# A change to a kernel

A Trainium2 kernel in raw Bass. Each change is traced through the code before it is run; then its result is given, and at the end why.

## The inputs

The reference program's inputs, by name, type and shape:

~~~text
r_dense: float32 [512, 128]
ids: int32 [512, 26]
tbl_0: float32 [1250, 128]
tbl_1: float32 [12500, 128]
tbl_2: float32 [125000, 128]
tbl_3: float32 [1000, 128]
tbl_4: float32 [1250, 128]
tbl_5: float32 [12500, 128]
tbl_6: float32 [1250, 128]
tbl_7: float32 [12500, 128]
tbl_8: float32 [1000, 128]
tbl_9: float32 [1000, 128]
tbl_10: float32 [12500, 128]
tbl_11: float32 [1000, 128]
tbl_12: float32 [12500, 128]
tbl_13: float32 [1000, 128]
tbl_14: float32 [1250, 128]
tbl_15: float32 [1250, 128]
tbl_16: float32 [1250, 128]
tbl_17: float32 [12500, 128]
tbl_18: float32 [1000, 128]
tbl_19: float32 [1250, 128]
tbl_20: float32 [12500, 128]
tbl_21: float32 [1250, 128]
tbl_22: float32 [1250, 128]
tbl_23: float32 [1250, 128]
tbl_24: float32 [12500, 128]
tbl_25: float32 [1250, 128]
W_top1: float32 [479, 512]
b_top1: float32 [512]
W_top2: float32 [512, 256]
b_top2: float32 [256]
W_top3: float32 [256, 1]
~~~

## The kernel

This version passes the check below. Parts that the changes do not touch are left out, as marked.

~~~python
import numpy as np
import concourse.bass as bass
from concourse import mybir
from contextlib import ExitStack
P = 128
B = 512
D = 128
TILES = B // P
ROWS = [1250, 12500, 125000, 1000, 1250, 12500, 1250, 12500, 1000, 1000, 12500, 1000, 12500,
        1000, 1250, 1250, 1250, 12500, 1000, 1250, 12500, 1250, 1250, 1250, 12500, 1250]
TABLES = len(ROWS)
FEATURES = TABLES + 1
HIDDEN1, HIDDEN2 = 512, 256
N1 = HIDDEN1 // P
SELECT_PARTS = 125
SELECTED_COUNT = 13
SELECTED = sorted((f for f in range(TABLES) if ROWS[f] <= 1250), key=lambda f: ROWS[f])[:SELECTED_COUNT]
GATHERED = [f for f in range(TABLES) if f not in SELECTED]
PLACES = [ROWS[f] // SELECT_PARTS for f in SELECTED]
MAX_PLACES = max(PLACES)
CHUNK0 = [sum(PLACES[:k]) for k in range(SELECTED_COUNT + 1)]
ROW0_AT = {n: at for at, n in enumerate(sorted(set(PLACES)))}
GROUP = 4
GROUPS = -(-len(GATHERED) // GROUP)
SLOTS = 32
SLOT_FEATURE = [f + 1 for f in GATHERED] + [f + 1 for f in SELECTED] + [0]
DENSE_SLOT = FEATURES - 1
SELECT_SLOT0 = len(GATHERED)
MOVING = FEATURES - 1
FOUR = P // SLOTS
BATCH = 8
BATCHES = P // (BATCH * FOUR)
TWO = 2
PAIR_COLUMNS = TWO * MOVING
GRAM_BANKS = 4
assert BATCH * PAIR_COLUMNS <= 512
HALF = SLOTS // 2
WIDE = MOVING - HALF + 1
NARROW = HALF - 1
TAIL_COLUMNS = HALF - WIDE
BIAS_AT = WIDE * SLOTS
PACKED = 3 * P
assert BIAS_AT < PACKED and TAIL_COLUMNS * (TAIL_COLUMNS + 1) // 2 <= HALF
def packed_at(j):
    if j >= HALF:
        return SLOTS * (j - HALF)
    if j > TAIL_COLUMNS:
        w = HALF - j
        return SLOTS * w + HALF + w
    return HALF + j * (j - 1) // 2
PAIR_CHUNKS = PACKED // P
DENSE_CHUNK = PAIR_CHUNKS
CHUNKS1 = PAIR_CHUNKS + 1
WARM_UP_PRODUCTS = 3, 2
ONEHOTS = 12
IDS_BUFFERS = 3
SPREAD_FIRST = 3
PART_BUFFERS = 3
AHEAD = 2
RAW_BUFFERS = 3
WEIGHT_LOADS = 3
W1_HALVES = 1, 0
WEIGHT_COLS = CHUNKS1 * HIDDEN1 // 2
LOADS = SELECTED_COUNT + WEIGHT_LOADS
EARLY = 2 * P
LATE_PARTS = 2
ROWS_BEHIND = 2
DIRECT = 2
PAIR_TILES = 2
LAST = TILES - 1
PAIRS = TILES // PAIR_TILES
SAMPLES = PAIR_TILES * P
BANKS1 = 2
BLOCKS = N1 // BANKS1
N2 = HIDDEN2 // P
assert BLOCKS * SAMPLES == 512 and N2 == 2
def raw_landed_at(n):
    return sum(32 if m < SELECTED_COUNT else 16 for m in range(n % RAW_BUFFERS, n + 1, RAW_BUFFERS))
def behind_pe(gather):
    return min(12 * gather // 5 - 12, CHUNK0[-1])
def late_places(part):
    return range(PLACES[-1] * part // LATE_PARTS, PLACES[-1] * (part + 1) // LATE_PARTS)
def schedule():
    order = [("keep_warm", WARM_UP_PRODUCTS[0])] + [("spread_ids", k) for k in range(SPREAD_FIRST)]
    order.append(("keep_warm", WARM_UP_PRODUCTS[1]))
    for k in range(SELECTED_COUNT):
        if k == 4:
            order.append(("dense_high", 0))
        order += [("select", k), ("rows", 1 if k >= ROWS_BEHIND else 0)]
    P0, P1, P2, P3 = ([("products", BATCHES * t + n) for n in range(BATCHES)] for t in range(TILES))
    row = ("rows", 1)
    order += [
        ("weights_in", 0), ("dense_low", 0),
        ("select_late", 0), P0[0], row, ("weights_in", 1),
        ("select_late", 1), P0[1], row,
        P0[2], P0[3], ("pack", 0), P1[0], row,
        P1[1], ("pack_act", 0), ("weights_in", 2), P1[2],
        P1[3], ("pack", 1), ("pairsT", 0), row,
        P2[0], ("pack_act", 1), P2[1], ("dense", 0), ("pairsT", 1),
        P2[2], ("layer1", 0), row,
        P2[3], ("pack", 2),
        P3[0], ("pack_act", 2), P3[1], ("dense", 1), ("pairsT", 2),
        P3[2], P3[3], ("pack", 3), ("pack_act", 3), ("layer2", 0),
        ("pairsT", 3), ("scores", 0), ("layer1", 1), ("layer2", 1), ("scores", 1),
    ]
    group = 0
    for step, n in order:
        if step == "rows":
            for group in range(group, group + n):
                yield step, group
            group += n > 0
        else:
            yield step, n
SCHEDULE = list(schedule())
assert [n for step, n in SCHEDULE if step == "rows"] == list(range(GROUPS * TILES))
def build(nc, idx, ids_by_table, dense_t, tables, w1, w2, b2, w3, out):
    fp32, fp32r, i32 = mybir.dt.float32, mybir.dt.float32r, mybir.dt.int32
    ALU, ACT = mybir.AluOpType, mybir.ActivationFunctionType
    with ExitStack() as ctx:
        def sb(name, shape, dt=fp32):
            return ctx.enter_context(nc.sbuf_tensor(name, shape, dt))
        def sem(name):
            return ctx.enter_context(nc.semaphore(name))
        idx_sb = sb("idx_sb", [P, TILES, TABLES], i32)
        ids_rel = sb("ids_rel", [P, IDS_BUFFERS, B])
        minus_row0 = sb("minus_row0", [P, len(ROW0_AT)])
# ... lines 127 to 129 left out
        table_h = sb("table_h", [P, PART_BUFFERS, MAX_PLACES, D], fp32r)
        table_l = sb("table_l", [P, PART_BUFFERS, MAX_PLACES, D], fp32r)
        onehot = sb("onehot", [P, ONEHOTS, B], fp32r)
# ... lines 133 to 139 left out
        ids_16_stored = nc.dram_tensor("ids_16_stored", (SELECTED_COUNT, B), mybir.dt.int16).ap()
        ids_all = sb("ids_all", [P, IDS_BUFFERS, B], mybir.dt.int16)
        ids_rows = sb("ids_rows", [SELECTED_COUNT, B], i32)
        ids_rows_r = sb("ids_rows_r", [P, B], fp32r)
        ones_at = sb("ones_at", [P, SELECTED_COUNT], fp32r)
# ... lines 145 to 150 left out
        w2_h, w2_l = (onehot[:, at:at + N1 // 2, :].rearrange("p c (u n) -> p (c u) n", n=HIDDEN2)
                      for at in (0, N1 // 2))
        h1T_h, h1T_l = (onehot[:, at:at + N1 // 2, :].rearrange("p c (u n) -> p (c u) n", n=SAMPLES)
                        for at in (N1, N1 + N1 // 2))
        b2_w3 = sb("b2_w3", [P, 2, N2])
        h2T = sb("h2T", [P, N2, SAMPLES])
        y_row = sb("y_row", [1, B])
        sums = ctx.enter_context(nc.psum_tensor("sums", [P, 2, 512], fp32))
        rowsT = ctx.enter_context(nc.psum_tensor("rowsT", [P, GROUP, P], fp32))
        mlpT = ctx.enter_context(nc.psum_tensor("mlpT", [P, 512], fp32))
        gram = ctx.enter_context(nc.psum_tensor("gram", [P, GRAM_BANKS, 512], fp32))
        idx_landed = sem("idx_landed")
        ids_rows_landed = sem("ids_rows_landed")
# ... lines 164 to 169 left out
        ids_spread = sem("ids_spread")
# ... lines 171 to 178 left out
        row0_ready = sem("row0_ready")
        ids_rel_done = sem("ids_rel_done")
# ... lines 181 to 183 left out
        load_low = sem("load_low")
        dense_copied = sem("dense_copied")
        dense_high = sem("dense_high")
        dense_low = sem("dense_low")
        onehot_built = sem("onehot_built")
        chunk_selected = sem("chunk_selected")
        late_selected = sem("late_selected")
        late_copied = sem("late_copied")
        selected_copied = sem("selected_copied")
        rows_turned = sem("rows_turned")
        rows_copied = sem("rows_copied")
        products_done = sem("products_done")
        low_quadrants_copied = sem("low_quadrants_copied")
        high_quadrants_copied = sem("high_quadrants_copied")
# ... lines 198 to 209 left out
        h2_by_dve = sem("h2_by_dve")
        y_summed = sem("y_summed")
        y_done = sem("y_done")
        stored = [sem(f"stored{t}") for t in range(PAIRS)]
        def slot_view(slot, samples=slice(0, B)):
            return featT[:, samples.start // P:samples.stop // P, :, :, slot].rearrange("p t g b -> p t b g")
        def by_sample(x):
            return x.rearrange("p (t b g) -> p t b g", b=FOUR, g=P // FOUR)
        def group_slots(m):
            return range(GROUP * (m % GROUPS), min(GROUP * (m % GROUPS) + GROUP, len(GATHERED)))
        def high_low(n):
            if n < SELECTED_COUNT:
                first = DIRECT if n == 0 else 0
                return [x[0:SELECT_PARTS, n % PART_BUFFERS, first:PLACES[n], :].rearrange("p r d -> p (r d)")
                        for x in (table_h, table_l)] + [SELECT_PARTS, first * D, PLACES[n] * D]
            n -= SELECTED_COUNT
            if n < 2:
                half = slice(W1_HALVES[n] * CHUNKS1 // 2, (W1_HALVES[n] + 1) * CHUNKS1 // 2)
                return [x[:, half, :].rearrange("p c n -> p (c n)") for x in (w1_h, w1_l)] + [P, 0, WEIGHT_COLS]
            return [x.rearrange("p c n -> p (c n)") for x in (w2_h, w2_l)] + [P, 0, N1 * HIDDEN2]
        def pairsT(t):
            bank = mlpT[:, 0:PACKED] if t < LAST else gram[:, 0, 0:PACKED]
            return bank.rearrange("p (c b) -> p c b", b=P)
        def pairs_of(x, t):
            return x[:, :, P * (t % PAIR_TILES):P * (t % PAIR_TILES + 1)]
        def hidden1(g):
            return [x[:, BLOCKS * g:BLOCKS * (g + 1), :].rearrange("p c b -> p (c b)") for x in (h1T_h, h1T_l)]
        def hidden2(o):
            return (rowsT[:, 0:SAMPLES // P, :].rearrange("p f b -> p (f b)"), mlpT[:, 0:SAMPLES])[o]
        score = rowsT[0:1, 0:SAMPLES // P, :].rearrange("p f b -> p (f b)")
        def table_parts(n, first=0, end=MAX_PLACES):
            cols = slice(first * D, min(end, PLACES[n]) * D)
            src = tables[SELECTED[n]].rearrange("(p r) d -> p (r d)", r=PLACES[n])
            return [(raw[lo:hi, n % RAW_BUFFERS, cols], src[lo:hi, cols]) for lo, hi in ((0, 112), (112, SELECT_PARTS))]
        block = ctx.enter_context(nc.Block())
        @block.sync
        def _(sp):
            sp.dma_start(ids_rows[:], ids_by_table).then_inc(ids_rows_landed, 16)
            for n in range(LOADS):
                buf = n % RAW_BUFFERS
                if n == AHEAD:
                    sp.wait_ge(ids_16_ready, 1)
                    sp.dma_start(ids_16_stored, ids_16[:]).then_inc(ids_16_out, 16)
                if SPREAD_FIRST <= n < SELECTED_COUNT:
                    if n == SPREAD_FIRST:
                        sp.wait_ge(ids_16_out, 16)
                    if n >= SPREAD_FIRST + IDS_BUFFERS:
                        sp.wait_ge(ids_rel_done, n - IDS_BUFFERS + 1)
                    sp.dma_start(ids_all[:, n % IDS_BUFFERS, :], ids_16_stored[n:n + 1, :].broadcast_to([P, B])
                                 ).then_inc(ids_landed[n % IDS_BUFFERS], 16)
                if n == 0:
                    for dst, src in table_parts(0, end=DIRECT):
                        sp.dma_start(dst, src).then_inc(first_places_landed, 16)
                    for dst, src in table_parts(0, first=DIRECT):
                        sp.dma_start(dst, src).then_inc(raw_landed[0], 16)
                    continue
                if n >= RAW_BUFFERS:
                    sp.wait_ge(load_low, n - RAW_BUFFERS + 1)
                if n == RAW_BUFFERS:
                    sp.wait_ge(chunk_selected, DIRECT)
                if n < SELECTED_COUNT:
                    for dst, src in table_parts(n):
                        sp.dma_start(dst, src).then_inc(raw_landed[buf], 16)
                elif n < SELECTED_COUNT + 2:
                    half = W1_HALVES[n - SELECTED_COUNT]
                    sp.dma_start(raw[:, buf, 0:WEIGHT_COLS], w1[:, WEIGHT_COLS * half:WEIGHT_COLS * (half + 1)]
                                 ).then_inc(raw_landed[buf], 16)
                else:
                    sp.dma_start(raw[:, buf, 0:N1 * HIDDEN2], w2).then_inc(raw_landed[buf], 16)
                if n == 3:
                    sp.dma_start(denseT[:], dense_t).then_inc(dense_landed, 16)
            for at, x in enumerate((b2, w3)):
                sp.dma_start(b2_w3[:, at, :], x.rearrange("o (c p) -> p (o c)", p=P), allow_slow_non_contiguous=True
                             ).then_inc(b2_w3_landed, 16)
            out_by_pair = out.rearrange("(t b) o -> t o b", b=SAMPLES)
            for n in range(PAIRS):
                sp.wait_ge(y_done, n + 1)
                sp.dma_start(out_by_pair[n], y_row[:, SAMPLES * n:SAMPLES * (n + 1)]).then_inc(stored[n], 16)
            for n in range(PAIRS):
                sp.wait_ge(stored[n], 16)
        @block.gpsimd
        def _(pool):
            nc.gpsimd.iota(partition[:], pattern=[[1, 1]], base=0, channel_multiplier=1,
                           allow_small_or_imprecise_dtypes=True).then_inc(partition_ready, 1)
            nc.gpsimd.memset(identity[:], 0.0).then_inc(identity_zeroed, 1)
            pool.wait_ge(identity_zeroed, 1)
            nc.gpsimd.affine_select(out=identity[:], in_=identity[:], compare_op=ALU.not_equal, fill=1.0, base=0,
                                    pattern=[[-1, P]], channel_multiplier=1).then_inc(identity_ready, 1)
            pool.wait_ge(idx_landed, 16)
            for t in range(TILES):
                for s, f in enumerate(GATHERED):
                    if t >= 1:
                        pool.wait_ge(rows_landed[s], 16 * t)
                    if t >= 2:
                        pool.wait_ge(rows_turned, GROUPS * (t - 2) + s // GROUP + 1)
                    chunks = behind_pe(len(GATHERED) * t + s)
                    if chunks > 0:
                        pool.wait_ge(chunk_selected, chunks)
                    pool.indirect_dma_start(
                        rows[:, t % 2, s, :], None, tables[f],
                        bass.IndirectOffsetOnAxis(ap=idx_sb[:, t, f:f + 1], axis=0)).then_inc(rows_landed[s], 16)
        def copy_batch(copy, n, quadrants):
            t, batch = divmod(n, BATCHES)
            for b in quadrants:
                rows_of_b = slice(SLOTS * b, SLOTS * (b + 1))
                blocks = gram[rows_of_b, n % GRAM_BANKS, 0:BATCH * PAIR_COLUMNS].rearrange(
                    "p (g k) -> p g k", k=PAIR_COLUMNS)
                src = blocks[:, :, MOVING * (b % TWO):MOVING * (b % TWO + 1)].rearrange("p g j -> p j g")
                last = copy(products[rows_of_b, t % 2, :, BATCH * batch:BATCH * (batch + 1)], src)
            return last
        def pack_narrow(copy, t, columns):
            for j in columns:
                last = copy(packed[:, t % 2, packed_at(j):packed_at(j) + j], narrow[:, j - 1, 0:j])
            return last
        @block.scalar
        def _(act):
            def load_in(n):
                high, _, parts, first, cols = high_low(n)
                act.wait_ge(raw_landed[n % RAW_BUFFERS], raw_landed_at(n))
                if PART_BUFFERS <= n < SELECTED_COUNT:
                    act.wait_ge(chunk_selected, CHUNK0[n - PART_BUFFERS + 1])
                elif n == LOADS - 1:
                    act.wait_ge(late_selected, PLACES[-1])
                nc.scalar.copy(high, raw[0:parts, n % RAW_BUFFERS, first:cols]).then_inc(load_high, 1)
            def ids_in(k):
                buf, at = k % IDS_BUFFERS, ROW0_AT[PLACES[k]]
                if k < SPREAD_FIRST:
                    act.wait_ge(ids_spread, k + 1)
                    ids = gram[0:SELECT_PARTS, k, :]
                else:
                    act.wait_ge(ids_landed[buf], 16 * len(range(SPREAD_FIRST + (k - SPREAD_FIRST) % IDS_BUFFERS, k + 1,
                                                                IDS_BUFFERS)))
                    ids = ids_all[0:SELECT_PARTS, buf, :]
                if k >= IDS_BUFFERS:
                    act.wait_ge(onehot_built, CHUNK0[k - IDS_BUFFERS + 1])
                nc.scalar.activation(ids_rel[0:SELECT_PARTS, buf, :], ids, ACT.Identity,
                                     bias=minus_row0[0:SELECT_PARTS, at:at + 1]).then_inc(ids_rel_done, 1)
            act.dma_start(idx_sb[:], idx.rearrange("p (t f) -> p t f", t=TILES)).then_inc(idx_landed, 16)
            act.wait_ge(partition_ready, 1)
            for places, at in ROW0_AT.items():
                nc.scalar.activation(minus_row0[:, at:at + 1], partition[:], ACT.Identity,
                                     scale=-float(places)).then_inc(row0_ready, 1)
            act.wait_ge(row0_ready, len(ROW0_AT))
            for k in range(AHEAD):
                ids_in(k)
                load_in(k)
            for step, n in SCHEDULE:
                if step == "select":
                    if n + AHEAD < SELECTED_COUNT:
                        ids_in(n + AHEAD)
                        load_in(n + AHEAD)
                    act.wait_ge(chunk_selected, CHUNK0[n + 1])
                    samples = slice(0, B if n < SELECTED_COUNT - 1 else EARLY)
                    nc.scalar.copy(slot_view(SELECT_SLOT0 + n, samples), by_sample(sums[:, n % 2, samples])
                                   ).then_inc(selected_copied, 1)
                elif step == "select_late" and n == LATE_PARTS - 1:
                    act.wait_ge(late_selected, PLACES[-1])
                    nc.scalar.copy(slot_view(SELECT_SLOT0 + SELECTED_COUNT - 1, slice(EARLY, B)),
                                   by_sample(sums[:, SELECTED_COUNT % 2, EARLY:B])).then_inc(late_copied, 1)
                elif step == "dense_high":
                    act.wait_ge(dense_landed, 16)
                    nc.scalar.copy(dense_h[:], denseT[:]).then_inc(dense_high, 1)
                    nc.scalar.copy(slot_view(DENSE_SLOT), by_sample(denseT[:])).then_inc(dense_copied, 1)
                elif step == "weights_in":
                    load_in(SELECTED_COUNT + n)
                elif step == "rows":
                    slots = group_slots(n)
                    act.wait_ge(rows_turned, n + 1)
                    dst = featT[:, n // GROUPS, :, :, slots[0]:slots[-1] + 1]
                    nc.scalar.copy(dst.rearrange("p g b f -> p f b g"),
                                   rowsT[:, 0:len(slots), :].rearrange("p f (b g) -> p f b g", b=FOUR)
                                   ).then_inc(rows_copied, 1)
                elif step == "products":
                    act.wait_ge(products_done, n + 1)
                    if n // BATCHES >= 2:
                        act.wait_ge(narrow_turned, n // BATCHES - 1)
                    copy_batch(nc.scalar.copy, n, (0, 1)).then_inc(low_quadrants_copied, 1)
                elif step == "pack_act":
                    act.wait_ge(narrow_turned, n + 1)
                    act.wait_ge(wide_turned, n + 1)
                    pack_narrow(nc.scalar.copy, n, range(2, HALF, 2)).then_inc(packed_by_act, 1)
                elif step == "pairsT":
                    if n >= PAIR_TILES:
                        act.wait_ge(h1_summed, BANKS1 * (n // PAIR_TILES))
                    act.wait_ge(pairs_turned, n + 1)
                    nc.scalar.copy(pairs_of(pairs_h, n), pairsT(n)).then_inc(pairs_high, 1)
                elif step == "layer1":
                    for g in range(BANKS1):
                        act.wait_ge(h1_summed, BANKS1 * n + g + 1)
                        if n >= 1:
                            act.wait_ge(h2_summed, N2 * n)
                        nc.scalar.activation(hidden1(g)[0], sums[:, g, :], ACT.Relu).then_inc(h1_high, 1)
                elif step == "layer2":
                    if n == 0:
                        act.wait_ge(b2_w3_landed, 32)
                    else:
                        act.wait_ge(y_summed, n)
                    act.wait_ge(h2_summed, N2 * n + 1)
                    nc.scalar.activation(h2T[:, 0, :], hidden2(0), ACT.Relu, bias=b2_w3[:, 0, 0:1]).then_inc(h2_by_act, 1)
                elif step == "scores":
                    act.wait_ge(y_summed, n + 1)
                    nc.scalar.copy(y_row[:, SAMPLES * n:SAMPLES * (n + 1)], score).then_inc(y_done, 1)
        @block.vector
        def _(dve):
            def load_in(n):
                high, low, parts, first, cols = high_low(n)
                if PART_BUFFERS <= n < SELECTED_COUNT:
                    dve.wait_ge(chunk_selected, CHUNK0[n - PART_BUFFERS + 1])
                elif n == LOADS - 1:
                    dve.wait_ge(late_selected, PLACES[-1])
                dve.wait_ge(load_high, n + 1)
                nc.vector.tensor_tensor(low, raw[0:parts, n % RAW_BUFFERS, first:cols], high.bitcast(fp32),
                                        ALU.subtract).then_inc(load_low, 1)
            def build_onehots(k, places):
                for c in places:
                    n = CHUNK0[k] + c
                    if n >= ONEHOTS:
                        dve.wait_ge(chunk_selected, n - ONEHOTS + 1)
                    nc.vector.tensor_scalar(onehot[0:SELECT_PARTS, n % ONEHOTS, :],
                                            ids_rel[0:SELECT_PARTS, k % IDS_BUFFERS, :], float(c), None,
                                            ALU.is_equal).then_inc(onehot_built, 1)
            nc.vector.memset(packed[:, :, BIAS_AT:], 0.0).then_inc(packed_set, 1)
            dve.wait_ge(packed_set, 1)
            nc.vector.memset(packed[:, :, BIAS_AT:BIAS_AT + 1], 1.0).then_inc(packed_set, 1)
            nc.vector.memset(ids_rows_r[:].bitcast(fp32), 0.0).then_inc(ids_rows_zeroed, 1)
            dve.wait_ge(identity_ready, 1)
            nc.vector.tensor_copy(ones_at[:], identity[:, 0:SELECTED_COUNT]).then_inc(ones_ready, 1)
            dve.wait_ge(ids_rows_zeroed, 1)
            dve.wait_ge(ids_rows_landed, 16)
            nc.vector.tensor_copy(ids_rows_r[0:SELECTED_COUNT, :], ids_rows[:]).then_inc(ids_rows_ready, 1)
            nc.vector.tensor_copy(ids_16[:], ids_rows[:]).then_inc(ids_16_ready, 1)
            for step, n in SCHEDULE:
                if step == "select":
                    dve.wait_ge(ids_rel_done, n + 1)
                    middle = PLACES[n] // 2
                    build_onehots(n, range(middle))
                    if n == 0:
                        load_in(0)
                        build_onehots(n, range(middle, PLACES[n]))
                    if n + 1 < SELECTED_COUNT:
                        load_in(n + 1)
                    if n >= 1:
                        build_onehots(n, range(middle, PLACES[n]))
                    if n == SELECTED_COUNT - 1:
                        nc.vector.memset(featT[:].rearrange("p t g b s -> p (t g b) s")[:, :, FEATURES:SLOTS], 0.0
                                         ).then_inc(padding_set, 1)
                elif step == "dense_low":
                    dve.wait_ge(dense_high, 1)
                    nc.vector.tensor_tensor(dense_l[:], denseT[:], dense_h[:].bitcast(fp32),
                                            ALU.subtract).then_inc(dense_low, 1)
                elif step == "weights_in":
                    load_in(SELECTED_COUNT + n)
                elif step == "products":
                    dve.wait_ge(products_done, n + 1)
                    if n // BATCHES >= 2:
                        dve.wait_ge(narrow_turned, n // BATCHES - 1)
                    copy_batch(nc.vector.tensor_copy, n, (2, 3)).then_inc(high_quadrants_copied, 1)
                elif step == "pack":
                    dve.wait_ge(low_quadrants_copied, BATCHES * (n + 1))
                    dve.wait_ge(high_quadrants_copied, BATCHES * (n + 1))
                    if n >= 2:
                        dve.wait_ge(pairs_turned, n - 1)
                    nc.vector.transpose(packed[:, n % 2, 0:BIAS_AT],
                                        products[:, n % 2, HALF - 1:, :].rearrange("p j g -> p (j g)")
                                        ).then_inc(wide_turned, 1)
                    if n >= 1:
                        dve.wait_ge(packed_by_act, n)
                        dve.wait_ge(packed_by_dve, n)
                    nc.vector.transpose(narrow[:].rearrange("p j i -> p (j i)"),
                                        products[:, n % 2, 0:HALF - 1, :].rearrange("p j g -> p (j g)")
                                        ).then_inc(narrow_turned, 1)
                    dve.wait_ge(wide_turned, n + 1)
                    dve.wait_ge(narrow_turned, n + 1)
                    pack_narrow(nc.vector.tensor_copy, n, range(1, HALF, 2)).then_inc(packed_by_dve, 1)
# ... lines 484 to 493 left out
                elif step == "layer2":
                    if n == 0:
                        dve.wait_ge(b2_w3_landed, 32)
                    else:
                        dve.wait_ge(y_summed, n)
                    dve.wait_ge(h2_summed, N2 * n + 2)
                    nc.vector.tensor_scalar(h2T[:, 1, :], hidden2(1), b2_w3[:, 0, 1:2], 0.0, ALU.add, ALU.max
                                            ).then_inc(h2_by_dve, 1)
        @block.tensor
        def _(pe):
            def layer1_block(u):
                return sums[:, u // BLOCKS, SAMPLES * (u % BLOCKS):SAMPLES * (u % BLOCKS + 1)]
            groups_turned = layers2_done = pairs_begun = 0
            for step, n in SCHEDULE:
                if step == "keep_warm":
                    pe.wait_ge(identity_ready, 1)
                    for _ in range(n):
                        nc.tensor.matmul(rowsT[:, 0, :], identity[:], identity[:], start=True, stop=True)
                elif step == "spread_ids":
                    if n == 0:
                        pe.wait_ge(ones_ready, 1)
                        pe.wait_ge(ids_rows_ready, 1)
                    nc.tensor.matmul(gram[:, n, :], ones_at[:, n:n + 1].broadcast_to([P, P]),
                                     ids_rows_r[:], start=True, stop=True).then_inc(ids_spread, 1)
                elif step == "select":
                    if n >= 1:
                        pe.wait_ge(load_low, n + 1)
                    if n >= 2:
                        pe.wait_ge(selected_copied, n - 1)
                    for c in range(PLACES[n]):
                        m = CHUNK0[n] + c
                        samples = slice(0, B if n < SELECTED_COUNT - 1 else EARLY)
                        dst, hot = sums[:, n % 2, samples], onehot[0:SELECT_PARTS, m % ONEHOTS, samples]
                        if m == 0:
                            pe.wait_ge(first_places_landed, 32)
                        if m == DIRECT:
                            pe.wait_ge(load_low, 1)
                        pe.wait_ge(onehot_built, m + 1)
                        if m < DIRECT:
                            nc.tensor.matmul(dst, raw[0:SELECT_PARTS, 0, D * c:D * (c + 1)], hot.bitcast(fp32),
                                             start=(c == 0), stop=False).then_inc(chunk_selected, 1)
                        else:
                            nc.tensor.matmul(dst, table_h[0:SELECT_PARTS, n % PART_BUFFERS, c, :], hot,
                                             start=(c == 0), stop=False)
                            nc.tensor.matmul(dst, table_l[0:SELECT_PARTS, n % PART_BUFFERS, c, :], hot,
                                             start=False, stop=(c == PLACES[n] - 1)).then_inc(chunk_selected, 1)
                elif step == "select_late":
                    if n == 0:
                        pe.wait_ge(selected_copied, SELECTED_COUNT - 1)
                    for c in late_places(n):
                        hot = onehot[0:SELECT_PARTS, (CHUNK0[-2] + c) % ONEHOTS, EARLY:B]
                        dst = sums[:, SELECTED_COUNT % 2, EARLY:B]
                        for part in (table_h, table_l):
                            last = nc.tensor.matmul(
                                dst, part[0:SELECT_PARTS, (SELECTED_COUNT - 1) % PART_BUFFERS, c, :], hot,
                                start=(c == 0 and part is table_h), stop=(c == PLACES[-1] - 1 and part is table_l))
                        last.then_inc(late_selected, 1)
                elif step == "rows":
                    t = n // GROUPS
                    if n == 0:
                        pe.wait_ge(identity_ready, 1)
                    else:
                        pe.wait_ge(rows_copied, n)
                    for i, s in enumerate(group_slots(n)):
                        pe.wait_ge(rows_landed[s], 16 * (t + 1))
                        last = nc.tensor.transpose(rowsT[:, i, :], rows[:, t % 2, s, :], identity[:])
                    last.then_inc(rows_turned, 1)
                    groups_turned = n + 1
                elif step == "products":
                    t, batch = divmod(n, BATCHES)
                    if n == 0:
                        pe.wait_ge(selected_copied, SELECTED_COUNT)
                        pe.wait_ge(dense_copied, 1)
                        pe.wait_ge(padding_set, 1)
                        pe.wait_ge(ids_rel_done, SELECTED_COUNT)
                    if n == BATCHES * EARLY // P:
                        pe.wait_ge(late_copied, 1)
                    if batch == 0:
                        pe.wait_ge(rows_copied, GROUPS * (t + 1))
                    if n >= GRAM_BANKS:
                        pe.wait_ge(low_quadrants_copied, n - GRAM_BANKS + 1)
                        pe.wait_ge(high_quadrants_copied, n - GRAM_BANKS + 1)
                    for m in range(BATCH):
                        for half in range(FOUR // TWO):
# ... lines 578 to 580 left out
                            last = nc.tensor.matmul(
                                dst.rearrange("p (b j) -> p b j", b=TWO),
                                two.rearrange("p b s -> p (b s)"), two[:, :, 1:FEATURES], start=True, stop=True)
                    last.then_inc(products_done, 1)
                elif step == "dense":
                    if n == 0:
                        pe.wait_ge(dense_low, 1)
                        pe.wait_ge(late_copied, 1)
                        pe.wait_ge(load_low, SELECTED_COUNT + 1)
                    else:
                        pe.wait_ge(h1_low, BANKS1 * n)
                    d_h, d_l = (x[:, SAMPLES * n:SAMPLES * (n + 1)] for x in (dense_h, dense_l))
                    for u in range(N1):
                        w_h, w_l = (x[:, DENSE_CHUNK, P * u:P * (u + 1)] for x in (w1_h, w1_l))
# ... lines 595 to 597 left out
                elif step == "pairsT":
# ... lines 599 to 604 left out
                    if layers2_done >= 1 and n < LAST:
                        pe.wait_ge(h2_by_dve, layers2_done)
                    for c in range(PAIR_CHUNKS):
                        last = nc.tensor.transpose(pairsT(n)[:, c, :], packed[:, n % 2, P * c:P * (c + 1)], identity[:])
                    last.then_inc(pairs_turned, 1)
                    pairs_begun = n + 1
                elif step == "layer1":
# ... lines 612 to 628 left out
                elif step == "layer2":
# ... lines 630 to 632 left out
                    else:
                        pe.wait_ge(y_done, n)
                    pe.wait_ge(pairs_low, pairs_begun)
                    for g in range(BANKS1):
                        units = range(BLOCKS * g, BLOCKS * (g + 1))
                        for o in range(N2):
# ... lines 639 to 643 left out
                            if g == BANKS1 - 1:
                                pe.wait_ge(h1_low, BANKS1 * (n + 1))
                                for u in range(N1):
                                    last = nc.tensor.matmul(hidden2(o), w2_h[:, u, P * o:P * (o + 1)], h1T_l[:, u, :],
                                                            start=False, stop=(u == N1 - 1))
                                last.then_inc(h2_summed, 1)
                    layers2_done = n + 1
                elif step == "scores":
                    if n == 0:
                        pe.wait_ge(b2_w3_landed, 32)
                    pe.wait_ge(h2_by_act, n + 1)
                    nc.tensor.matmul(score, b2_w3[:, 1, 0:1], h2T[:, 0, :], start=True, stop=False)
                    pe.wait_ge(h2_by_dve, n + 1)
                    nc.tensor.matmul(score, b2_w3[:, 1, 1:2], h2T[:, 1, :], start=False, stop=True
                                     ).then_inc(y_summed, 1)
def pair_row(a, b):
    return a * (FEATURES - 1) - a * (a - 1) // 2 + (b - a - 1)
def arrange_w1(w, b):
    arranged = np.zeros((CHUNKS1 * P, HIDDEN1), w.dtype)
    for j in range(1, FEATURES):
        for i in range(j):
            arranged[packed_at(j) + i] = w[pair_row(*sorted((SLOT_FEATURE[i], SLOT_FEATURE[j])))]
    arranged[BIAS_AT] = b
    arranged[DENSE_CHUNK * P:] = w[FEATURES * (FEATURES - 1) // 2:]
    return arranged.reshape(CHUNKS1, P, HIDDEN1).transpose(1, 0, 2).reshape(P, CHUNKS1 * HIDDEN1)
def kernel(**inputs):
    import concourse.bacc as bacc
    from concourse.bass_utils import run_bass_kernel_spmd
    ids, dense = np.asarray(inputs["ids"]), np.asarray(inputs["r_dense"])
# ... lines 673 to 685 left out
    aps = {name: nc.dram_tensor(name, a.shape, mybir.dt.from_np(a.dtype), kind="ExternalInput").ap()
           for name, a in host.items()}
    out = nc.dram_tensor("y_out", (B, 1), mybir.dt.float32, kind="ExternalOutput").ap()
# ... lines 689 to 692 left out
~~~

## The check

Each version is built for the chip and then run in the instruction-level simulator with its race detector on. The run must end, and the outputs must be finite and agree with the reference within bounds. A version can fail by a data race, a semaphore race, a deadlock, NaN or inf, wrong values, a read of memory that it has not written, or a refusal by the build. The simulator fills memory that was never written with NaN and refuses most reads of bytes that still belong to an earlier tile.

## Change 1, to the kernel above

~~~diff
--- before.py
+++ after.py
@@ -51,7 +51,8 @@
 PAIR_CHUNKS = PACKED // P
 DENSE_CHUNK = PAIR_CHUNKS
 CHUNKS1 = PAIR_CHUNKS + 1
-WARM_UP_PRODUCTS = 3, 2
+WARM_UP_PRODUCTS = 3
+HEAD = 2
 ONEHOTS = 12
 IDS_BUFFERS = 3
 SPREAD_FIRST = 3
@@ -62,10 +63,9 @@
 W1_HALVES = 1, 0
 WEIGHT_COLS = CHUNKS1 * HIDDEN1 // 2
 LOADS = SELECTED_COUNT + WEIGHT_LOADS
-EARLY = 2 * P
-LATE_PARTS = 2
+ACT_SAMPLES = 2 * P
 ROWS_BEHIND = 2
-DIRECT = 2
+DIRECT = 3
 PAIR_TILES = 2
 LAST = TILES - 1
 PAIRS = TILES // PAIR_TILES
@@ -78,11 +78,8 @@
     return sum(32 if m < SELECTED_COUNT else 16 for m in range(n % RAW_BUFFERS, n + 1, RAW_BUFFERS))
 def behind_pe(gather):
     return min(12 * gather // 5 - 12, CHUNK0[-1])
-def late_places(part):
-    return range(PLACES[-1] * part // LATE_PARTS, PLACES[-1] * (part + 1) // LATE_PARTS)
 def schedule():
-    order = [("keep_warm", WARM_UP_PRODUCTS[0])] + [("spread_ids", k) for k in range(SPREAD_FIRST)]
-    order.append(("keep_warm", WARM_UP_PRODUCTS[1]))
+    order = [("keep_warm", WARM_UP_PRODUCTS)] + [("spread_ids", k) for k in range(SPREAD_FIRST)]
     for k in range(SELECTED_COUNT):
         if k == 4:
             order.append(("dense_high", 0))
@@ -90,13 +87,11 @@
     P0, P1, P2, P3 = ([("products", BATCHES * t + n) for n in range(BATCHES)] for t in range(TILES))
     row = ("rows", 1)
     order += [
-        ("weights_in", 0), ("dense_low", 0),
-        ("select_late", 0), P0[0], row, ("weights_in", 1),
-        ("select_late", 1), P0[1], row,
-        P0[2], P0[3], ("pack", 0), P1[0], row,
-        P1[1], ("pack_act", 0), ("weights_in", 2), P1[2],
-        P1[3], ("pack", 1), ("pairsT", 0), row,
-        P2[0], ("pack_act", 1), P2[1], ("dense", 0), ("pairsT", 1),
+        P0[0], ("weights_in", 0), ("dense_low", 0), row, P0[1], ("weights_in", 1), P0[2], row,
+        P0[3], ("pack", 0), P1[0], P1[1], row,
+        ("pack_act", 0), ("weights_in", 2), P1[2],
+        P1[3], ("pack", 1), ("pairsT", 0),
+        P2[0], ("pack_act", 1), P2[1], ("dense", 0), row, ("pairsT", 1),
         P2[2], ("layer1", 0), row,
         P2[3], ("pack", 2),
         P3[0], ("pack_act", 2), P3[1], ("dense", 1), ("pairsT", 2),
@@ -154,7 +149,8 @@
                         for at in (N1, N1 + N1 // 2))
         b2_w3 = sb("b2_w3", [P, 2, N2])
         h2T = sb("h2T", [P, N2, SAMPLES])
-        y_row = sb("y_row", [1, B])
+        y_row = sb("y_row", [1, SAMPLES])
+        y_col = sb("y_col", [P, PAIR_TILES])
         sums = ctx.enter_context(nc.psum_tensor("sums", [P, 2, 512], fp32))
         rowsT = ctx.enter_context(nc.psum_tensor("rowsT", [P, GROUP, P], fp32))
         mlpT = ctx.enter_context(nc.psum_tensor("mlpT", [P, 512], fp32))
@@ -187,8 +183,7 @@
         dense_low = sem("dense_low")
         onehot_built = sem("onehot_built")
         chunk_selected = sem("chunk_selected")
-        late_selected = sem("late_selected")
-        late_copied = sem("late_copied")
+        last_copied_by_dve = sem("last_copied_by_dve")
         selected_copied = sem("selected_copied")
         rows_turned = sem("rows_turned")
         rows_copied = sem("rows_copied")
@@ -237,6 +232,7 @@
         def hidden2(o):
             return (rowsT[:, 0:SAMPLES // P, :].rearrange("p f b -> p (f b)"), mlpT[:, 0:SAMPLES])[o]
         score = rowsT[0:1, 0:SAMPLES // P, :].rearrange("p f b -> p (f b)")
+        score_col = rowsT[:, 0, 0:PAIR_TILES]
         def table_parts(n, first=0, end=MAX_PLACES):
             cols = slice(first * D, min(end, PLACES[n]) * D)
             src = tables[SELECTED[n]].rearrange("(p r) d -> p (r d)", r=PLACES[n])
@@ -281,10 +277,11 @@
             for at, x in enumerate((b2, w3)):
                 sp.dma_start(b2_w3[:, at, :], x.rearrange("o (c p) -> p (o c)", p=P), allow_slow_non_contiguous=True
                              ).then_inc(b2_w3_landed, 16)
-            out_by_pair = out.rearrange("(t b) o -> t o b", b=SAMPLES)
-            for n in range(PAIRS):
-                sp.wait_ge(y_done, n + 1)
-                sp.dma_start(out_by_pair[n], y_row[:, SAMPLES * n:SAMPLES * (n + 1)]).then_inc(stored[n], 16)
+            sp.wait_ge(y_done, 1)
+            sp.dma_start(out[0:SAMPLES, :].rearrange("(t p) o -> p (t o)", p=P), y_col[:],
+                         allow_slow_non_contiguous=True).then_inc(stored[0], 16)
+            sp.wait_ge(y_done, 2)
+            sp.dma_start(out[SAMPLES:B, :].rearrange("b o -> o b"), y_row[:]).then_inc(stored[1], 16)
             for n in range(PAIRS):
                 sp.wait_ge(stored[n], 16)
         @block.gpsimd
@@ -329,12 +326,12 @@
                 if PART_BUFFERS <= n < SELECTED_COUNT:
                     act.wait_ge(chunk_selected, CHUNK0[n - PART_BUFFERS + 1])
                 elif n == LOADS - 1:
-                    act.wait_ge(late_selected, PLACES[-1])
+                    act.wait_ge(chunk_selected, CHUNK0[-1])
                 nc.scalar.copy(high, raw[0:parts, n % RAW_BUFFERS, first:cols]).then_inc(load_high, 1)
             def ids_in(k):
                 buf, at = k % IDS_BUFFERS, ROW0_AT[PLACES[k]]
                 if k < SPREAD_FIRST:
-                    act.wait_ge(ids_spread, k + 1)
+                    act.wait_ge(ids_spread, k + 2)
                     ids = gram[0:SELECT_PARTS, k, :]
                 else:
                     act.wait_ge(ids_landed[buf], 16 * len(range(SPREAD_FIRST + (k - SPREAD_FIRST) % IDS_BUFFERS, k + 1,
@@ -359,13 +356,9 @@
                         ids_in(n + AHEAD)
                         load_in(n + AHEAD)
                     act.wait_ge(chunk_selected, CHUNK0[n + 1])
-                    samples = slice(0, B if n < SELECTED_COUNT - 1 else EARLY)
+                    samples = slice(0, B if n < SELECTED_COUNT - 1 else ACT_SAMPLES)
                     nc.scalar.copy(slot_view(SELECT_SLOT0 + n, samples), by_sample(sums[:, n % 2, samples])
                                    ).then_inc(selected_copied, 1)
-                elif step == "select_late" and n == LATE_PARTS - 1:
-                    act.wait_ge(late_selected, PLACES[-1])
-                    nc.scalar.copy(slot_view(SELECT_SLOT0 + SELECTED_COUNT - 1, slice(EARLY, B)),
-                                   by_sample(sums[:, SELECTED_COUNT % 2, EARLY:B])).then_inc(late_copied, 1)
                 elif step == "dense_high":
                     act.wait_ge(dense_landed, 16)
                     nc.scalar.copy(dense_h[:], denseT[:]).then_inc(dense_high, 1)
@@ -408,7 +401,7 @@
                     nc.scalar.activation(h2T[:, 0, :], hidden2(0), ACT.Relu, bias=b2_w3[:, 0, 0:1]).then_inc(h2_by_act, 1)
                 elif step == "scores":
                     act.wait_ge(y_summed, n + 1)
-                    nc.scalar.copy(y_row[:, SAMPLES * n:SAMPLES * (n + 1)], score).then_inc(y_done, 1)
+                    nc.scalar.copy(*((y_col[:], score_col) if n == 0 else (y_row[:], score))).then_inc(y_done, 1)
         @block.vector
         def _(dve):
             def load_in(n):
@@ -416,7 +409,7 @@
                 if PART_BUFFERS <= n < SELECTED_COUNT:
                     dve.wait_ge(chunk_selected, CHUNK0[n - PART_BUFFERS + 1])
                 elif n == LOADS - 1:
-                    dve.wait_ge(late_selected, PLACES[-1])
+                    dve.wait_ge(chunk_selected, CHUNK0[-1])
                 dve.wait_ge(load_high, n + 1)
                 nc.vector.tensor_tensor(low, raw[0:parts, n % RAW_BUFFERS, first:cols], high.bitcast(fp32),
                                         ALU.subtract).then_inc(load_low, 1)
@@ -440,9 +433,17 @@
             nc.vector.tensor_copy(ids_16[:], ids_rows[:]).then_inc(ids_16_ready, 1)
             for step, n in SCHEDULE:
                 if step == "select":
+                    if n == 0:
+                        dve.wait_ge(ids_spread, 1)
+                        dve.wait_ge(row0_ready, len(ROW0_AT))
+                        at = ROW0_AT[PLACES[0]]
+                        for c in range(HEAD):
+                            nc.vector.tensor_scalar(onehot[0:SELECT_PARTS, c, :], gram[0:SELECT_PARTS, SPREAD_FIRST, :],
+                                                    minus_row0[0:SELECT_PARTS, at:at + 1], float(c), ALU.add,
+                                                    ALU.is_equal).then_inc(onehot_built, 1)
                     dve.wait_ge(ids_rel_done, n + 1)
                     middle = PLACES[n] // 2
-                    build_onehots(n, range(middle))
+                    build_onehots(n, range(HEAD if n == 0 else 0, middle))
                     if n == 0:
                         load_in(0)
                         build_onehots(n, range(middle, PLACES[n]))
@@ -453,6 +454,10 @@
                     if n == SELECTED_COUNT - 1:
                         nc.vector.memset(featT[:].rearrange("p t g b s -> p (t g b) s")[:, :, FEATURES:SLOTS], 0.0
                                          ).then_inc(padding_set, 1)
+                        dve.wait_ge(selected_copied, SELECTED_COUNT)
+                        samples = slice(ACT_SAMPLES, B)
+                        nc.vector.tensor_copy(slot_view(SELECT_SLOT0 + n, samples), by_sample(sums[:, n % 2, samples])
+                                              ).then_inc(last_copied_by_dve, 1)
                 elif step == "dense_low":
                     dve.wait_ge(dense_high, 1)
                     nc.vector.tensor_tensor(dense_l[:], denseT[:], dense_h[:].bitcast(fp32),
@@ -513,8 +518,9 @@
                     if n == 0:
                         pe.wait_ge(ones_ready, 1)
                         pe.wait_ge(ids_rows_ready, 1)
-                    nc.tensor.matmul(gram[:, n, :], ones_at[:, n:n + 1].broadcast_to([P, P]),
-                                     ids_rows_r[:], start=True, stop=True).then_inc(ids_spread, 1)
+                    for bank in (SPREAD_FIRST, 0) if n == 0 else (n,):
+                        nc.tensor.matmul(gram[:, bank, :], ones_at[:, n:n + 1].broadcast_to([P, P]),
+                                         ids_rows_r[:], start=True, stop=True).then_inc(ids_spread, 1)
                 elif step == "select":
                     if n >= 1:
                         pe.wait_ge(load_low, n + 1)
@@ -522,8 +528,7 @@
                         pe.wait_ge(selected_copied, n - 1)
                     for c in range(PLACES[n]):
                         m = CHUNK0[n] + c
-                        samples = slice(0, B if n < SELECTED_COUNT - 1 else EARLY)
-                        dst, hot = sums[:, n % 2, samples], onehot[0:SELECT_PARTS, m % ONEHOTS, samples]
+                        dst, hot = sums[:, n % 2, :], onehot[0:SELECT_PARTS, m % ONEHOTS, :]
                         if m == 0:
                             pe.wait_ge(first_places_landed, 32)
                         if m == DIRECT:
@@ -537,17 +542,6 @@
                                              start=(c == 0), stop=False)
                             nc.tensor.matmul(dst, table_l[0:SELECT_PARTS, n % PART_BUFFERS, c, :], hot,
                                              start=False, stop=(c == PLACES[n] - 1)).then_inc(chunk_selected, 1)
-                elif step == "select_late":
-                    if n == 0:
-                        pe.wait_ge(selected_copied, SELECTED_COUNT - 1)
-                    for c in late_places(n):
-                        hot = onehot[0:SELECT_PARTS, (CHUNK0[-2] + c) % ONEHOTS, EARLY:B]
-                        dst = sums[:, SELECTED_COUNT % 2, EARLY:B]
-                        for part in (table_h, table_l):
-                            last = nc.tensor.matmul(
-                                dst, part[0:SELECT_PARTS, (SELECTED_COUNT - 1) % PART_BUFFERS, c, :], hot,
-                                start=(c == 0 and part is table_h), stop=(c == PLACES[-1] - 1 and part is table_l))
-                        last.then_inc(late_selected, 1)
                 elif step == "rows":
                     t = n // GROUPS
                     if n == 0:
@@ -566,8 +560,8 @@
                         pe.wait_ge(dense_copied, 1)
                         pe.wait_ge(padding_set, 1)
                         pe.wait_ge(ids_rel_done, SELECTED_COUNT)
-                    if n == BATCHES * EARLY // P:
-                        pe.wait_ge(late_copied, 1)
+                    if n == BATCHES * ACT_SAMPLES // P:
+                        pe.wait_ge(last_copied_by_dve, 1)
                     if batch == 0:
                         pe.wait_ge(rows_copied, GROUPS * (t + 1))
                     if n >= GRAM_BANKS:
@@ -585,7 +579,8 @@
                 elif step == "dense":
                     if n == 0:
                         pe.wait_ge(dense_low, 1)
-                        pe.wait_ge(late_copied, 1)
+                        pe.wait_ge(selected_copied, SELECTED_COUNT)
+                        pe.wait_ge(last_copied_by_dve, 1)
                         pe.wait_ge(load_low, SELECTED_COUNT + 1)
                     else:
                         pe.wait_ge(h1_low, BANKS1 * n)
@@ -652,10 +647,19 @@
                     if n == 0:
                         pe.wait_ge(b2_w3_landed, 32)
                     pe.wait_ge(h2_by_act, n + 1)
-                    nc.tensor.matmul(score, b2_w3[:, 1, 0:1], h2T[:, 0, :], start=True, stop=False)
-                    pe.wait_ge(h2_by_dve, n + 1)
-                    nc.tensor.matmul(score, b2_w3[:, 1, 1:2], h2T[:, 1, :], start=False, stop=True
-                                     ).then_inc(y_summed, 1)
+                    if n == 0:
+                        pe.wait_ge(h2_by_dve, 1)
+                        for o in range(N2):
+                            for t in range(PAIR_TILES):
+                                last = nc.tensor.matmul(score_col[:, t:t + 1], h2T[:, o, P * t:P * (t + 1)],
+                                                        b2_w3[:, 1, o:o + 1], start=(o == 0 and t == 0),
+                                                        stop=(o == N2 - 1 and t == PAIR_TILES - 1))
+                        last.then_inc(y_summed, 1)
+                    else:
+                        nc.tensor.matmul(score, b2_w3[:, 1, 0:1], h2T[:, 0, :], start=True, stop=False)
+                        pe.wait_ge(h2_by_dve, n + 1)
+                        nc.tensor.matmul(score, b2_w3[:, 1, 1:2], h2T[:, 1, :], start=False, stop=True
+                                         ).then_inc(y_summed, 1)
 def pair_row(a, b):
     return a * (FEATURES - 1) - a * (a - 1) // 2 + (b - a - 1)
 def arrange_w1(w, b):
~~~

### Trace

1. Hunks in order.
- Constants: `WARM_UP_PRODUCTS = 3`, new `HEAD = 2`, `EARLY` becomes `ACT_SAMPLES` = 256, `DIRECT` 2 to 3, `late_places` removed.
- `schedule`: second `keep_warm` and both `select_late` steps removed; `rows`, `weights_in`, `dense_low` moved.
- Buffers: `y_row` [1,256], new `y_col` [128,2], view `score_col = rowsT[:, 0, 0:2]`.
- Semaphores: `late_selected`, `late_copied` out, `last_copied_by_dve` in.
- SP: two new stores.
- ACT: last `load_in` waits `chunk_selected`; `ids_spread` wait is k+2; late copy removed; score copy split.
- DVE: two head one-hots from `gram` bank 3; copy of `sums[:, 0, 256:512]`.
- PE: extra spread into bank 3; select over all 512 samples; `select_late` removed; new waits; column scores for pair 0.

2. Constants. Seven tables have 1000 rows (PLACES 8) and six selected ones have 1250 (PLACES 10), so `CHUNK0[-1]` = 116 and `CHUNK0[12]` = 106. GATHERED = 13, GROUPS = 4, 16 row groups. The select loop gives rows for k = 2..12, 11 groups. The tail has `row` five times: groups 11 to 15. The assert holds. Tile t needs `rows_copied` ≥ 4(t+1): P2[0] needs 12, P3[0] needs 16. Group 15 comes after `layer1 0`, before P3[0]. No product waits on a later row step.

3. `ids_spread`. PE increments in the order bank 3 (1), bank 0 (2), bank 1 (3), bank 2 (4). `ids_in(k)` waits k+2: 2, 3, 4 for banks 0, 1, 2. DVE waits 1 for bank 3. `gram` has 4 banks, so index 3 is in range. DVE reads bank 3 while PE writes banks 0 to 2 and ACT reads them: different banks.

4. Head one-hots. Operands: one PSUM tensor input, an SBUF pointer scalar `minus_row0[0:125, at]`, an immediate, SBUF output; legal for VectorE. `minus_row0` is written by ACT under `row0_ready`, and DVE waits for `len(ROW0_AT)` = 2. The value `(id − 8p) == c` equals what `ids_in(0)` plus `build_onehots` form. `onehot_built` reaches 2, then `range(2, 4)` and `range(4, 8)` give 8; PE's wait m+1 still counts slots in order. Who next writes bank 3? Products batch 3, behind PE waits on `onehot_built` up to 116, which include these two increments. Ordered.

5. `DIRECT = 3`. `first_places_landed` covers columns 0..383 of `raw` buffer 0; PE reads `raw[.., D*c:D*(c+1)]` for m = 0..2. `high_low(0)` starts at place 3, and PE waits `load_low` 1 at m = 3. SP's load 3 into buffer 0 waits `chunk_selected` ≥ 3. All derive from the one constant and agree.

6. Removed `select_late`. Its waits: `selected_copied` 12, and it fed `late_selected`, `late_copied`. The w2 load writes `onehot` slots 0..3. The last reader of `onehot` is now chunk 115, and both engines wait `chunk_selected` ≥ 116. DVE's own one-hot writes precede those chunks through `onehot_built`. `h1T` (slots 4..7) is written behind `h1_summed`, a later PE increment. Table 12 accumulates into `sums` bank 0 over 512 columns, one bank, after `selected_copied` 11 (table 10's copy). ACT copies samples 0..255 and makes `selected_copied` 13. DVE waits 13 before reading 256..511, so the two reads of bank 0 do not overlap, as the Trainium skill page "PSUM — Partial Sum Buffer" requires even for two readers. `dense 0` overwrites `sums` after waiting 13 and `last_copied_by_dve`; bank 1's last read (increment 12) is included.

7. `featT`. The DVE copy writes tiles 2, 3, slot 25. The preceding memset covers slots 27..31 only. Products n = 4·256/128 = 8, the first of tile 2, waits `last_copied_by_dve`. Products 0..7 read tiles 0, 1. Closed.

8. Moved `weights_in`. On ACT, products 0 now precedes `load_in(13)`. PE products 0 needs `selected_copied` 13, `dense_copied`, `padding_set`, `ids_rel_done` 13, `rows_copied` 4, all earlier on their engines. SP load 13 waits `load_low` 11, load 14 waits 12, load 15 waits `load_low` 13 and `load_low` 13 comes in select 11. `dense 0` waits `load_low` 14, made in `weights_in 0`. No cycle. Whether `w1_h` aliases another buffer is in left-out declarations; both loads moved later, behind more waits.

9. Moved rows against `rowsT`. Group 14 now sits between `dense 0` and `pairsT 1`, group 15 as before. Each waits `rows_copied` n before PE rewrites `rowsT`. Pool's tile 3 gathers wait `rows_turned` 4+s//4+1 ≤ 8 and `behind_pe` ≤ 110 for gather 51, both met before the tail. `layer2 0` writes `rowsT` after P3[0]'s wait on `rows_copied` 16. The waits of `pairsT`, `layer1` and `layer2` on PE are partly left out; the order of those steps among themselves is unchanged.

10. Column scores. Shapes: stationary `h2T[:, o, 128t:128(t+1)]` [128,128], moving [128,1], output [128,1] fp32. `score_col` overwrites `hidden2(0)`; ACT's read is covered by `h2_by_act` 1, and `h2_by_dve` 1 covers the second `h2T` half. Flags: (o0,t0) start, clears bits of the bank on all four quadrants and writes column 0. (o0,t1) has no start; column 1's bit is clear, so it overwrites. (o1,t0) and (o1,t1) accumulate. This is the first idiom of the same PSUM page: start only on the first matmul, disjoint columns. The page warns that disjoint partitions do not suffice; here the columns are disjoint. The simulator follows these bits. A builder check of a one-column fp32 moving operand, or of a column without its own start, is not something the Trainium skill states.

11. After the scores. ACT copies `score_col` after `y_summed` 1. `layer2 1` rewrites `rowsT` after `pe.wait_ge(y_done, n)`. ACT and DVE rewrite `h2T` after `y_summed` 1, attached to the last of the four matmuls; matmuls complete in program order per the Trainium skill page "TensorE: Matmul & The Clock Gate". Scores 1 keeps the old path, with start, into `y_row`, which is written once.

12. Stores. `y_col[p, t]` is sample 128t+p; the destination `(t p) o -> p (t o)` maps p, t to row 128t+p, each named once, 256 single-element runs with the slow flag set. The second store writes rows 256..511 contiguously. Separate semaphores `stored[0]`, `stored[1]`, both awaited.

13. Weighing. No race, cycle, unwritten read or wrong index follows from the printed lines. The riskiest new accesses are the DVE read of `sums` bank 0 beside ACT's, closed by `dve.wait_ge(selected_copied, SELECTED_COUNT)`, and the two-column accumulation, closed by `start=(o == 0 and t == 0)`. The remaining risk is a build refusal of the column matmuls. The version is expected to pass.

Verdict before the run: it passes the check (chance of passing: 80 in 100).

### Result

The version passed the check.

## Why change 1 passed

A near version failed with a data race:

~~~text
PsumBankConflict: PSUM bank conflict (core 0): DVE READ(gram) and the earlier Activation READ(gram) both use PSUM bank 4, partitions 0-31, and nothing orders them: the earlier instruction is Activation instruction #4 and engine DVE is only synchronized with Activation instructions through #3.
Prior Instruction I-411 : ACT Activation wait:S[ids_spread]>=1 out=[dt.float32@ids_rel_set:[[1536, 125], [1, 512]]] in=[dt.float32@gram_set:[[2048, 125], [1, 512]], dt.float32@minus_row0_set:[[2, 125], [1, 1]], 1, 0] func=ActivationFunctionType.Identity  update:S[ids_rel_done]++1
[cut]
~~~

From that version to this one:

~~~diff
--- before.py
+++ after.py
@@ -332,5 +332,5 @@
                 buf, at = k % IDS_BUFFERS, ROW0_AT[PLACES[k]]
                 if k < SPREAD_FIRST:
-                    act.wait_ge(ids_spread, k + 1)
+                    act.wait_ge(ids_spread, k + 2)
                     ids = gram[0:SELECT_PARTS, k, :]
                 else:
@@ -439,5 +439,5 @@
                         at = ROW0_AT[PLACES[0]]
                         for c in range(HEAD):
-                            nc.vector.tensor_scalar(onehot[0:SELECT_PARTS, c, :], gram[0:SELECT_PARTS, 0, :],
+                            nc.vector.tensor_scalar(onehot[0:SELECT_PARTS, c, :], gram[0:SELECT_PARTS, SPREAD_FIRST, :],
                                                     minus_row0[0:SELECT_PARTS, at:at + 1], float(c), ALU.add,
                                                     ALU.is_equal).then_inc(onehot_built, 1)
@@ -455,5 +455,5 @@
                         nc.vector.memset(featT[:].rearrange("p t g b s -> p (t g b) s")[:, :, FEATURES:SLOTS], 0.0
                                          ).then_inc(padding_set, 1)
-                        dve.wait_ge(chunk_selected, CHUNK0[-1])
+                        dve.wait_ge(selected_copied, SELECTED_COUNT)
                         samples = slice(ACT_SAMPLES, B)
                         nc.vector.tensor_copy(slot_view(SELECT_SLOT0 + n, samples), by_sample(sums[:, n % 2, samples])
@@ -519,6 +519,7 @@
                         pe.wait_ge(ones_ready, 1)
                         pe.wait_ge(ids_rows_ready, 1)
-                    nc.tensor.matmul(gram[:, n, :], ones_at[:, n:n + 1].broadcast_to([P, P]),
-                                     ids_rows_r[:], start=True, stop=True).then_inc(ids_spread, 1)
+                    for bank in (SPREAD_FIRST, 0) if n == 0 else (n,):
+                        nc.tensor.matmul(gram[:, bank, :], ones_at[:, n:n + 1].broadcast_to([P, P]),
+                                         ids_rows_r[:], start=True, stop=True).then_inc(ids_spread, 1)
                 elif step == "select":
                     if n >= 1:
~~~

The new head one-hots make DVE a reader of `gram` while ACT's `ids_in(0)` reads the same ids. The Trainium skill page "PSUM — Partial Sum Buffer" states the rule: two engines on one bank × quadrant collide, reads against reads included. The message agrees with it.

In the near version DVE read `gram[0:SELECT_PARTS, 0, :]`. The message names I-411, the activation into `ids_rel` with `ids_spread>=1`, against a DVE read of `gram` in PSUM bank 4. That read's line is cut, but it is the head `tensor_scalar`: DVE's other reads of `gram` come after its waits on `ids_rel_done`. For the ids, both engines waited on PE alone. DVE's `row0_ready` wait covers only earlier ACT instructions, and `ids_rel_done` is awaited after the head loop.

This version separates the two readers by bank. `for bank in (SPREAD_FIRST, 0) if n == 0 else (n,)` writes table 0's ids twice. DVE reads `gram[0:SELECT_PARTS, SPREAD_FIRST, :]` and ACT keeps indices 0 to 2. The extra increment comes first, so `act.wait_ge(ids_spread, k + 2)` gives 2, 3, 4. The diff also makes DVE's read of `sums` bank 0 wait for ACT's copy, by `dve.wait_ge(selected_copied, SELECTED_COUNT)`; the message does not report that pair.

In the original kernel ACT's read was safe because DVE first read `gram` in `copy_batch`, after `products_done`, and PE waits for `ids_rel_done` before products 0. Behaviour on the chip: not run.

The trace in hindsight. Step 3 decided it: DVE and ACT read different banks, and the `ids_spread` counts are right.

Step 2 is false: "Seven tables have 1000 rows" and "six selected ones have 1250". `ROWS` holds six tables of 1000, so seven of 1250 are selected. `CHUNK0[-1]` = 6·8 + 7·10 = 118, not 116, and `CHUNK0[12]` = 108, not 106.

Step 4's "up to 116" is 118. Step 6's "chunk 115" is 117 and "≥ 116" is ≥ 118. The orderings stand, since the waits use `CHUNK0[-1]`.

Steps 8 and 9 rested on left-out lines. The pass settles step 10's doubt: the build accepts the column matmuls.

To carry over. When a change gives a PSUM tensor a second reading engine, check that the two reads use different banks or quadrants, or that one waits for the other, on its semaphore or through another engine's waits as PE's did in the original kernel; a shared wait on the producing matmul does not order them. If a duplicate matmul is added to separate the banks, recount every wait on its semaphore.
